# Vector-engine order inside an attention slot: PV row sums and reciprocal issued ahead of the low-half probability eviction

A Trainium2 kernel in raw Bass, reviewed for correctness before it was run.

## The reference

~~~python
import numpy as np
import jax
import jax.numpy as jnp
def _softmax(x, axis=-1):
    return jax.nn.softmax(x, axis=axis)
def _gelu(x):
    return jax.nn.gelu(x, approximate=True)
def _silu(x):
    return jax.nn.silu(x)
def _sigmoid(x):
    return jax.nn.sigmoid(x)
def _layernorm(x, axis=-1, eps=1e-05):
    m = jnp.mean(x, axis=axis, keepdims=True)
    v = jnp.var(x, axis=axis, keepdims=True)
    return (x - m) / jnp.sqrt(v + eps)
def _scatter_add(tgt, idx, src, axis=0):
    return tgt.at[idx].add(src)
def _segment_sum(src, seg, n):
    return jax.ops.segment_sum(src, seg, n)
kernel_name = 'mk_flamingo_gated_d1_seqx_r8_0a4924'
def setup_inputs(seed: int=0):
    np.random.seed(seed)
    _w = jnp.asarray
    def _rec_inputs():
        import jax
        import jax.numpy as jnp
        _rk = jax.random.key(seed)
        x = 7.22e-05 + 1 * jax.random.normal(jax.random.fold_in(_rk, 1), (8, 128, 256), jnp.float32)
        _lenS = 128 - jax.random.randint(jax.random.fold_in(_rk, 7), (8,), 0, max(1, 128 // 4) + 1, jnp.int32)
        _lenS2 = 128 - jax.random.randint(jax.random.fold_in(_rk, 8), (8,), 0, max(1, 128 // 4) + 1, jnp.int32)
        _ctx_512P = jax.random.normal(jax.random.fold_in(_rk, 11), (8, 16, 64), jnp.float32)
        _ctx_512c = jax.random.dirichlet(jax.random.fold_in(_rk, 511), 0.3 * jnp.ones((16,), jnp.float32), (8, 128))
        _ctx_512t = jnp.einsum('bsk,bkd->bsd', _ctx_512c, _ctx_512P)
        _ctx_512t = _ctx_512t * jax.lax.rsqrt(jnp.mean(jnp.square(_ctx_512t)) + 1e-12) * 0.953939
        ctx_512 = -0.000514642 + 1.00011 * (_ctx_512t + 0.3 * jax.random.normal(jax.random.fold_in(_rk, 611), (8, 128, 64), jnp.float32))
        _g = jax.random.normal(jax.random.fold_in(_rk, 9001), (2, 1), jnp.float32)
        _g = jnp.sign(_g) * jnp.maximum(jnp.abs(_g), 1.0) + (_g == 0) * 1.0
        g_xattn = _g[0]
        g_ffn = _g[1]
        return (x, ctx_512, g_xattn, g_ffn)
    x, ctx_512, g_xattn, g_ffn = _rec_inputs()
    def _L0_xattn_setup():
        import jax, jax.numpy as jnp
        import numpy as np
        B, S, H, NH, L = (2, 256, 256, 16, 64)
        HD = H // NH
        key = jax.random.key(seed)
        k1, k2, k3, k4, k5 = jax.random.split(key, 5)
        scale = 0.02
        return {'q': jax.random.normal(k1, (B, S, H), dtype=jnp.float32), 'latent_kv': jax.random.normal(k2, (B, S, L), dtype=jnp.float32), 'Wq': jax.random.normal(k3, (H, H), dtype=jnp.float32) * scale, 'Wkv_expand': jax.random.normal(k4, (2 * H, L), dtype=jnp.float32) * scale, 'Wout': jax.random.normal(k5, (H, H), dtype=jnp.float32) * scale}
    _L0_xattn_all = _L0_xattn_setup()
    _L0_xattn_in = {k: v for k, v in _L0_xattn_all.items() if k in ('Wq', 'Wkv_expand', 'Wout')}
    del _L0_xattn_all
    def _L0_ffn_setup():
        import jax, jax.numpy as jnp
        import numpy as np
        B, T, D = (4, 256, 256)
        E = 8
        K = 2
        F = 1024 // (E // 2)
        key = jax.random.key(seed)
        ks = jax.random.split(key, 5)
        s_in = 1.0 / np.sqrt(D)
        s_mid = 1.0 / np.sqrt(F)
        x = jax.random.normal(ks[0], (B, T, D), dtype=jnp.float32)
        Wr = jax.random.normal(ks[1], (D, E), dtype=jnp.float32) * s_in
        Wg = jax.random.normal(ks[2], (E, D, F), dtype=jnp.float32) * s_in
        Wu = jax.random.normal(ks[3], (E, D, F), dtype=jnp.float32) * s_in
        Wd = jax.random.normal(ks[4], (E, F, D), dtype=jnp.float32) * s_mid
        return {'x': x, 'Wr': Wr, 'Wg': Wg, 'Wu': Wu, 'Wd': Wd}
    _L0_ffn_all = _L0_ffn_setup()
    _L0_ffn_in = {k: v for k, v in _L0_ffn_all.items() if k in ('Wr', 'Wg', 'Wu', 'Wd')}
    del _L0_ffn_all
    return {'x': x, 'ctx_512': ctx_512, 'g_xattn': g_xattn, 'g_ffn': g_ffn, 'L0_xattn_Wq': _L0_xattn_in['Wq'], 'L0_xattn_Wkv_expand': _L0_xattn_in['Wkv_expand'], 'L0_xattn_Wout': _L0_xattn_in['Wout'], 'L0_ffn_Wr': _L0_ffn_in['Wr'], 'L0_ffn_Wg': _L0_ffn_in['Wg'], 'L0_ffn_Wu': _L0_ffn_in['Wu'], 'L0_ffn_Wd': _L0_ffn_in['Wd']}
def reference(x, ctx_512, g_xattn, g_ffn, L0_xattn_Wq, L0_xattn_Wkv_expand, L0_xattn_Wout, L0_ffn_Wr, L0_ffn_Wg, L0_ffn_Wu, L0_ffn_Wd):
    import jax
    import jax.numpy as jnp
    def _L0_xattn_ref(q, latent_kv, Wq, Wkv_expand, Wout):
        import jax, jax.numpy as jnp
        import numpy as np
        B, S, H, NH, L = (2, 256, 256, 16, 64)
        HD = H // NH
        b, sq, _ = q.shape
        sk = latent_kv.shape[1]
        qp = q @ Wq.T
        kv = latent_kv @ Wkv_expand.T
        k, v = jnp.split(kv, 2, axis=-1)
        qh = qp.reshape(b, sq, NH, HD).transpose(0, 2, 1, 3)
        kh = k.reshape(b, sk, NH, HD).transpose(0, 2, 1, 3)
        vh = v.reshape(b, sk, NH, HD).transpose(0, 2, 1, 3)
        inv_sqrt_d = 1.0 / jnp.sqrt(jnp.float32(HD))
        scores = jnp.einsum('bhqd,bhkd->bhqk', qh, kh) * inv_sqrt_d
        causal = jnp.tril(jnp.ones((sq, sk), dtype=bool))
        scores = jnp.where(causal, scores, jnp.finfo(scores.dtype).min)
        attn = jax.nn.softmax(scores, axis=-1)
        out = jnp.einsum('bhqk,bhkd->bhqd', attn, vh)
        out = out.transpose(0, 2, 1, 3).reshape(b, sq, H)
        return out @ Wout.T
    def _L0_ffn_ref(x, Wr, Wg, Wu, Wd):
        import jax, jax.numpy as jnp
        import numpy as np
        B, T, D = (4, 256, 256)
        E = 8
        K = 2
        F = 1024 // (E // 2)
        probs = jax.nn.softmax(x @ Wr, axis=-1)
        topk_w, topk_idx = jax.lax.top_k(probs, K)
        topk_w = topk_w / jnp.sum(topk_w, axis=-1, keepdims=True)
        output = jnp.zeros_like(x)
        for i in range(E):
            sel = topk_idx == i
            w_i = jnp.sum(topk_w * sel.astype(x.dtype), axis=-1, keepdims=True)
            h = jax.nn.silu(x @ Wg[i]) * (x @ Wu[i])
            e_out = h @ Wd[i]
            output = output + w_i * e_out
        return output
    x = x + jnp.tanh(g_xattn[0]) * _L0_xattn_ref(_layernorm(x, axis=-1), ctx_512, L0_xattn_Wq, L0_xattn_Wkv_expand, L0_xattn_Wout)
    x = x + jnp.tanh(g_ffn[0]) * _L0_ffn_ref(_layernorm(x, axis=-1), L0_ffn_Wr, L0_ffn_Wg, L0_ffn_Wu, L0_ffn_Wd)
    return x
_drawn_inputs = setup_inputs
def setup_inputs(seed=0):
    import zlib
    import numpy as np
    out = dict(_drawn_inputs(seed))
    spreads = {}
    factors = {'L0_xattn_Wq': 39.376}
    for name, (base, spread) in spreads.items():
        noise = np.random.default_rng([zlib.crc32(name.encode()), seed]).standard_normal(out[name].shape)
        drawn = base * np.exp(spread * noise) if base else spread * noise
        out[name] = jnp.asarray(drawn.astype(out[name].dtype))
    for name, factor in factors.items():
        out[name] = (out[name] * factor).astype(out[name].dtype)
    return out
~~~

## The kernel before

This version passed the check below.

Parts that the change does not touch are left out, as marked.

~~~python
from contextlib import ExitStack
import concourse.bass as bass
from concourse import mybir
ALU = mybir.AluOpType
ACT = mybir.ActivationFunctionType
AX_X = mybir.AxisListType.X
F32 = mybir.dt.float32
F32R = mybir.dt.float32r
BF16 = mybir.dt.bfloat16
F16 = mybir.dt.float16
U32 = mybir.dt.uint32
P = 128
MASKED = -3.0e38
EPS = 1e-5
def build_gated_block(nc, x, ctxT, g_attn, g_ffn, WqT, WkvT, WoT, Wr, Wgu, Wd, consts, consts16, out):
    NTOK, D = x.shape
    L = ctxT.shape[0]
    NB = NTOK // P
    KC = D // P
    HD = 16
    NH = D // HD
    HPC = P // HD
    E, _, F2 = Wgu.shape
    GH = 4
    GPB = NH // GH
    NG = NB * GPB
    SLOTS = 2 * GPB
    VW = 3 * HD + 2
    BANK = 512
    WPE = KC * F2 + KC * D
    PIECE = 512
    PIECES = WPE // PIECE
    TOPK = 2
    NTILES = TOPK * NB + E - 1
    ROUNDS = (NTILES + 1) // SLOTS
    QSCALE = HD ** -0.5
    PSCALE = 4096.0
    ROUND = 1.5 * 2.0 ** 23
    assert L * 2 == P and D == KC * P and F2 == 2 * D and NB == 8 and E == 8 and (NTILES + 1) % SLOTS == 0
    with ExitStack() as ctx:
        def sb(name, shape, dt=F32):
            return ctx.enter_context(nc.sbuf_tensor(name, shape, dt))
        def sem(name):
            return ctx.enter_context(nc.semaphore(name))
        ps = ctx.enter_context(nc.psum_tensor("ps", [P, 8, BANK], F32))
# ... lines 46 to 51 left out
        W = sb("W", [P, E, 2, WPE], F32R)
# ... lines 53 to 55 left out
        ptl = sb("ptl", [P, 2, BANK], F16)
        attr = sb("attr", [P, D])
        att = sb("att", [P, D])
        rT = sb("rT", [P, 2, 2, KC, P], F32R)
# ... lines 60 to 73 left out
        negm = sb("negm", [P, 2, GH])
        rinv = sb("rinv", [P, HPC])
        gate = sb("gate", [P, 2])
        tg = sb("tg", [P, 2])
# ... lines 78 to 83 left out
        J = NTILES + 1
        tile_expert = sb("tile_expert", [P, J], U32)
        idx = sb("idx", [P, 2, J], U32)
        xnd = nc.dram_tensor("xnd", (NTOK, D), F32, kind="Internal").ap()
        yout = nc.dram_tensor("yout", (TOPK * NTOK + NTILES * P, D), F32, kind="Internal").ap()
# ... lines 89 to 92 left out
        identf = const(P)
        fulls = const(NB).unsqueeze(1).to_broadcast([P, E, NB])
        upto = const(E * E).rearrange("p (e j) -> p e j", e=E)
        falling = const(E)
# ... lines 97 to 103 left out
        NQ = 4 * NTOK
# ... lines 105 to 141 left out
        NA = TOPK * NB * P
# ... lines 143 to 161 left out
        kq_loaded = [sem(f"kq_loaded{u}") for u in range(2)]
        scores_done, negm_done, exp_done, turned, pth_done, ptl_done, pv_done = (
            sem(n) for n in ("scores_done", "negm_done", "exp_done", "turned", "pth_done", "ptl_done", "pv_done"))
        sums_done, att_done, attT_done, attT_hi, attT_lo, oproj_done, x1_done = (
            sem(n) for n in ("sums_done", "att_done", "attT_done", "attT_hi", "attT_lo", "oproj_done", "x1_done"))
        mean2, squares2, eps2, rsum2, rstd2_done, norm2, x2T_done, x2T_hi, x2T_lo = (
            sem(n) for n in ("mean2", "squares2", "eps2", "rsum2", "rstd2_done", "norm2", "x2T_done", "x2T_hi", "x2T_lo"))
# ... lines 169 to 185 left out
        out_v = out.rearrange("(b p) d -> p b d", p=P)
        TURN_LAG, EVICT_LAG, PV_LAG, HALF0_LAG, HALF1_LAG = 1, 2, 3, 5, 7
        ATT_T_LAG, ATT_LO_LAG, OPROJ_LAG, X1_LAG, SQUARES_LAG, POW_LAG = 8, 8, 9, 9, 10, 10
        NORM2_LAG, X2T_LAG, X2T_OUT_LAG = 11, 11, 11
        ROUTER_SLOT = NG + 2
        QUARTER = NTOK // 4
        FILL_P0, FILL_TAIL, FILL_MOE = 12, 12, 10
        TAIL = X2T_OUT_LAG - GPB + 1
        PREFETCHES = 16 * (HPC + 1)
        def due(i, s, lag, step=1, last=NG):
            n = s - lag
            if n % step:
                return False
            return not isinstance(i, int) or 0 <= SLOTS * i + n < last
        def last_lag(lag, i, s):
            early = isinstance(i, int) and i > 0 and s >= (4 if lag == X2T_LAG else 3)
            return lag - 1 if early else lag
        def schedule(eng, body, iterations, tail):
            body(0, range(SLOTS))
# ... lines 205 to 207 left out
        X_LAG, GU_LAG, H_LAG, Y_LAG, SEND_LAG = 0, 1, 2, 3, 7
        def tile_due(i, s, lag):
            return not isinstance(i, int) or 1 <= SLOTS * i + s - lag <= NTILES
        def tile_past(i, s, lag, back):
            return not isinstance(i, int) or SLOTS * i + s - lag > back
        HALF = NTOK // 2
        JOBS = []
# ... lines 215 to 223 left out
        def _(sp):
# ... lines 225 to 240 left out
            def prefetch(u, b):
                for j in range(HPC):
                    rows = slice(HD * j, HD * j + HD)
                    sp.dma_start(f(kbd[rows, u, :, j, :]), f(kT[rows, :, bass.ts(b, P)])).then_inc(kq_loaded[u], 16)
                sp.dma_start(f(qb[:, u, :, :]), f(qT[:, :, bass.ts(b, P)])).then_inc(kq_loaded[u], 16)
# ... lines 246 to 288 left out
            for q in range(2):
                part = slice(q * NB // 2, (q + 1) * NB // 2)
                for k in range(TOPK):
                    sp.dma_start(yk[:, k, part, :], yout_v[k, :, part, :]).then_inc(yk_in[k][q], 16)
            for t in range(NB):
                q, n = t // (NB // 2), t % (NB // 2)
# ... lines 295 to 301 left out
        def _(pool):
# ... lines 303 to 318 left out
            nc.gpsimd.tensor_tensor(wq[:, 1], rawq, f(wq[:, 0]), ALU.subtract).then_inc(wq_split, 1)
            nc.gpsimd.memset(vx[:, :, :, 3 * HD:VW], 1.0).then_inc(ones_set, 1)
            nc.gpsimd.memset(f(kbd[:, 1, :, :, :]), 0.0).then_inc(kbd_zeroed, 1)
            for pair in range(NB // 2):
# ... lines 323 to 325 left out
                pool.wait_ge(v2_done, pair + 1)
                r = vres[:, pair % 2, :].rearrange("p (g d) -> p g d", d=HD)
                v = vx[:, 2 * pair:2 * pair + 2, :, :].rearrange("p b h w -> p (b h) w")
                nc.gpsimd.tensor_tensor(v[:, :, 2 * HD:3 * HD], r, v[:, :, HD:2 * HD],
                                        ALU.subtract).then_inc(v3_done, 1)
            pool.wait_ge(wr_hi, 1)
            nc.gpsimd.tensor_tensor(wr[:, 1], wrr[:, :, :], f(wr[:, 0]), ALU.subtract).then_inc(wr_split, 1)
            def split_piece(e, n, slot, count):
                part = slice(PIECE * n, PIECE * n + PIECE)
                src = stage[:, slot, part]
                hi = W[:, bass.ds(e, 1), 0, part].rearrange("p e w -> p (e w)")
                lo = W[:, bass.ds(e, 1), 1, part].rearrange("p e w -> p (e w)")
                nc.gpsimd.tensor_tensor(hi, src, one[:, :].to_broadcast([P, PIECE]), ALU.mult).then_inc(w_hi, 1)
                pool.wait_ge(w_hi, count)
                nc.gpsimd.tensor_tensor(lo, src, f(hi), ALU.subtract).then_inc(w_split, 1)
            PIECE_SLOTS = {2: (0,), 3: (1,), 4: (2,), 6: (3,), 7: (4, 5)}
            def body(i, slots):
                for s in slots:
                    if due(i, s, last_lag(POW_LAG, i, s), GPB):
                        n = (s - last_lag(POW_LAG, i, s)) // GPB
                        u = n % 2
                        b = 2 * i + n
                        pool.wait_ge(squares2, b + 1)
                        nc.gpsimd.tensor_tensor(mv2[:, u, 1:2], mv2[:, u, 1:2], d_eps, ALU.add).then_inc(eps2, 1)
                        pool.wait_ge(eps2, b + 1)
                        nc.gpsimd.tensor_tensor(mv2[:, u, 1:2], mv2[:, u, 1:2], mhalf[:, 0, :], ALU.pow).then_inc(rsum2, 1)
# ... lines 352 to 391 left out
            for q in range(2):
                t = (q + 1) * NB // 2 - 1
                pool.wait_ge(add0_done, t + 1)
                pool.wait_ge(weighted, q + 1)
                nc.gpsimd.tensor_tensor(xs[:, t, :], xs[:, t, :], ys[:, t, :], ALU.add).then_inc(last_done, 1)
        @block.scalar
        def _(act):
# ... lines 399 to 405 left out
            def second_part(pair):
                act.wait_ge(job_lo, job("v", pair))
                v = vx[:, 2 * pair:2 * pair + 2, :, :].rearrange("p b h w -> p (b h) w")
                nc.scalar.copy(v[:, :, HD:2 * HD], vres[:, pair % 2, :].rearrange("p (g d) -> p g d", d=HD)
                               ).then_inc(v2_done, 1)
            for n, (kind, a, hf) in enumerate(JOBS):
                bank = ps[:, n % 8, :]
                act.wait_ge(job_done, n + 1)
                if kind == "k":
                    op = nc.scalar.copy(kT[:, a, bass.ts(hf, HALF)], bank)
                elif kind == "q":
                    op = nc.scalar.activation(qT[:, a, bass.ts(hf, HALF)], bank, ACT.Copy, scale=QSCALE)
                elif kind == "t":
                    op = nc.scalar.copy(xT[:, 0, :, bass.ts(a, 2 * P)], bank.rearrange("p (c t) -> p c t", c=KC))
                else:
                    v = vx[:, 2 * a:2 * a + 2, :, :].rearrange("p b h w -> p (b h) w")
                    op = nc.scalar.copy(v[:, :, 0:HD], bank.rearrange("p (g d) -> p g d", d=HD))
                op.then_inc(job_hi, 1)
                for pair in range(NB // 2):
# ... lines 425 to 432 left out
            def body(i, slots):
                for s in slots:
                    if due(i, s, EVICT_LAG):
                        n = s - EVICT_LAG
                        act.wait_ge(turned, SLOTS * i + n + 1)
                        if not isinstance(i, int) or SLOTS * i + n >= 2:
                            act.wait_ge(pv_done, SLOTS * i + n - 1)
                        nc.scalar.activation(pth[:, n % 2, :], ps[:, 2 + n % 2, :], ACT.Copy,
                                             scale=PSCALE).then_inc(pth_done, 1)
                    if due(i, s, last_lag(SQUARES_LAG, i, s), GPB):
                        n = (s - last_lag(SQUARES_LAG, i, s)) // GPB
                        act.wait_ge(mean2, 2 * i + n + 1)
                        nc.scalar.activation(junk[:, :], nrm[:, 2 + n % 2, :], ACT.Square, bias=nm2[:, n % 2, :],
                                             accum_out=mv2[:, n % 2, 1:2]).then_inc(squares2, 1)
                    if due(i, s, last_lag(ATT_LO_LAG, i, s), GPB):
                        n = (s - last_lag(ATT_LO_LAG, i, s)) // GPB
                        act.wait_ge(attT_done, 2 * i + n + 1)
                        if not isinstance(i, int) or 2 * i + n >= 1:
                            act.wait_ge(oproj_done, 2 * i + n)
                        nc.scalar.copy(rT[:, 0, 0], ps[:, 6, 0:KC * P].rearrange("p (c t) -> p c t", c=KC)
                                       ).then_inc(attT_hi, 1)
                    if due(i, s, 0):
                        act.wait_ge(negm_done, SLOTS * i + s + 1)
                        if not isinstance(i, int) or i > 0 or s >= 2:
# ... lines 457 to 463 left out
                        op.then_inc(exp_done, 1)
                    if due(i, s, last_lag(X2T_OUT_LAG, i, s), GPB):
                        n = (s - last_lag(X2T_OUT_LAG, i, s)) // GPB
                        act.wait_ge(x2T_done, 2 * i + n + 2)
# ... lines 468 to 517 left out
        def _(dve):
            nc.vector.memset(f(kbd[:, 0, :, :, :]), 0.0).then_inc(kbd_zeroed, 1)
            def statistics(half):
# ... lines 521 to 528 left out
                t = bass.ts(half, NB // 2)
                nc.vector.tensor_scalar(mv[:, t, 1:2], mv[:, t, 1:2], EPS, None, ALU.add).then_inc(eps1, 1)
            def normalise(half):
                dve.wait_ge(rstd1, half + 1)
# ... lines 533 to 536 left out
                                            ALU.subtract, ALU.mult).then_inc(norm1, 1)
            statistics(0)
            dve.wait_ge(wkv_hi, 1)
            nc.vector.tensor_tensor(wkv[L:P, :], rawkv[L:P, :], f(wkv[L:P, :]), ALU.subtract).then_inc(wkv_split, 1)
            normalise(0)
            statistics(1)
            def job_low(n):
                kind, a, hf = JOBS[n]
                bank = ps[:, n % 8, :]
                dve.wait_ge(job_hi, n + 1)
                if kind == "k":
                    half = bass.ts(hf, HALF)
                    op = nc.vector.tensor_tensor(kT[:, KC + a, half], bank, f(kT[:, a, half]), ALU.subtract)
                elif kind == "q":
                    half = bass.ts(hf, HALF)
                    op = nc.vector.scalar_tensor_tensor(qT[:, KC + a, half], bank, QSCALE, f(qT[:, a, half]),
                                                        ALU.mult, ALU.subtract)
                elif kind == "t":
                    op = nc.vector.tensor_tensor(xT[:, 1, :, bass.ts(a, 2 * P)], bank.rearrange("p (c t) -> p c t", c=KC),
                                                 f(xT[:, 0, :, bass.ts(a, 2 * P)]), ALU.subtract)
                else:
                    if a >= 2:
                        dve.wait_ge(v3_done, a - 1)
                    v = vx[:, 2 * a:2 * a + 2, :, :].rearrange("p b h w -> p (b h) w")
                    op = nc.vector.tensor_tensor(vres[:, a % 2, :].rearrange("p (g d) -> p g d", d=HD),
                                                 bank.rearrange("p (g d) -> p g d", d=HD), v[:, :, 0:HD], ALU.subtract)
                op.then_inc(job_lo, 1)
            for n in range(len(JOBS)):
                if n == job("q", 0, 0) - 1:
                    normalise(1)
                job_low(n)
            def normalise2(i, s):
                if due(i, s, last_lag(NORM2_LAG, i, s), GPB):
                    n = (s - last_lag(NORM2_LAG, i, s)) // GPB
                    b, u = 2 * i + n, n % 2
                    dve.wait_ge(rstd2_done, b + 1)
                    if not isinstance(i, int) or b >= 2:
                        dve.wait_ge(x2T_done, b + 1)
                    nc.vector.tensor_scalar(nrm[:, u, :], nrm[:, 2 + u, :], nm2[:, u, :], rstd2[:, u, :],
                                            ALU.add, ALU.mult).then_inc(norm2, 1)
            def body(i, slots):
                for s in slots:
                    if due(i, s, 0):
                        dve.wait_ge(scores_done, SLOTS * i + s + 1)
                        if not isinstance(i, int) or i > 0 or s >= 2:
                            dve.wait_ge(exp_done, SLOTS * i + s - 1)
                        nc.vector.tensor_reduce(negm[:, s % 2, :], ps[:, s % 2, :].rearrange("p (h k) -> p h k", h=GH),
                                                AX_X, ALU.max, negate=True).then_inc(negm_done, 1)
                    if not isinstance(i, int):
                        normalise2(i, s)
                    if due(i, s, EVICT_LAG):
                        n = s - EVICT_LAG
                        dve.wait_ge(pth_done, SLOTS * i + n + 1)
                        if not isinstance(i, int) or SLOTS * i + n >= 2:
                            dve.wait_ge(pv_done, SLOTS * i + n - 1)
                        nc.vector.scalar_tensor_tensor(ptl[:, n % 2, :], ps[:, 2 + n % 2, :], PSCALE,
                                                       pth[:, n % 2, :], ALU.mult, ALU.subtract).then_inc(ptl_done, 1)
                    for part, lag in ((0, HALF0_LAG), (1, HALF1_LAG)):
                        if due(i, s, lag, GPB):
                            n = (s - lag) // GPB
                            half = 2 * (2 * i + n) + part
                            bank = ps[:, 4 + part, :].rearrange("p (h w) -> p h w", w=64)
                            o = slice(P * part, P * part + P)
                            dve.wait_ge(pv_done, GPB * (2 * i + n) + 2 * part + 2)
                            nc.vector.tensor_reduce(attr[:, o].rearrange("p (h d) -> p h d", d=HD),
                                                    bank[:, :, 0:3 * HD].rearrange("p h (c d) -> p h d c", c=3),
                                                    AX_X, ALU.add).then_inc(sums_done, 1)
                            nc.vector.reciprocal(rinv[:, :].unsqueeze(2),
                                                 bank[:, :, 3 * HD:3 * HD + 1]).then_inc(sums_done, 1)
                            dve.wait_ge(sums_done, 2 * half + 2)
                            if not isinstance(i, int) or 2 * i + n >= 1:
                                dve.wait_ge(attT_done, 2 * i + n)
                            nc.vector.tensor_tensor(att[:, o].rearrange("p (h d) -> p h d", d=HD),
                                                    attr[:, o].rearrange("p (h d) -> p h d", d=HD),
                                                    rinv[:, :].unsqueeze(2).to_broadcast([P, HPC, HD]),
                                                    ALU.mult).then_inc(att_done, 1)
                    if isinstance(i, int):
                        normalise2(i, s)
                    if due(i, s, last_lag(ATT_LO_LAG, i, s), GPB):
                        n = (s - last_lag(ATT_LO_LAG, i, s)) // GPB
                        dve.wait_ge(attT_hi, 2 * i + n + 1)
                        if not isinstance(i, int) or 2 * i + n >= 1:
                            dve.wait_ge(oproj_done, 2 * i + n)
                        nc.vector.tensor_tensor(rT[:, 0, 1], ps[:, 6, 0:KC * P].rearrange("p (c t) -> p c t", c=KC),
                                                f(rT[:, 0, 0]), ALU.subtract).then_inc(attT_lo, 1)
                    if due(i, s, last_lag(X1_LAG, i, s), GPB):
                        n = (s - last_lag(X1_LAG, i, s)) // GPB
                        b, u = 2 * i + n, n % 2
                        xb = xs[:, bass.ds(b, 1), :].rearrange("p b d -> p (b d)")
                        dve.wait_ge(oproj_done, b + 1)
                        if isinstance(i, int) and 2 * i + n == 0:
                            dve.wait_ge(tg_set, 1)
                        if not isinstance(i, int) or b >= 2:
                            dve.wait_ge(xn_stored[u], 32 + 32 * (i + n // 2))
                        nc.vector.scalar_tensor_tensor(nrm[:, 2 + u, :], ps[:, 7, 0:D], tg[:, 0:1], xb, ALU.mult, ALU.add,
                                                       accum_out=mv2[:, u, 0:1]).then_inc(x1_done, 1)
                        dve.wait_ge(x1_done, b + 1)
                        nc.vector.tensor_scalar(nm2[:, u, :], mv2[:, u, 0:1], -1.0 / D, None, ALU.mult).then_inc(mean2, 1)
                    if due(i, s, last_lag(X2T_OUT_LAG, i, s), GPB):
                        n = (s - last_lag(X2T_OUT_LAG, i, s)) // GPB
                        b = 2 * i + n
                        dve.wait_ge(x2T_hi, b + 1)
                        nc.vector.tensor_tensor(xT[:, 1, :, bass.ts(b, P)],
                                                ps[:, 6, 0:KC * P].rearrange("p (c t) -> p c t", c=KC),
                                                f(xT[:, 0, :, bass.ts(b, P)]), ALU.subtract).then_inc(x2T_lo, 1)
            schedule(dve, body, NB // 2, TAIL)
            steps = [0]
            def step(ins, running=0):
                steps[0] += 1
                ins.then_inc(rt_step, 1)
                dve.wait_ge(rt_step, steps[0] - running)
            def over_e(ap):
                return ap.unsqueeze(2).to_broadcast([P, NB, E])
            dve.wait_ge(rt_T, 1)
            logits = ps[:, 2, 0:NB * E].rearrange("p (t e) -> p t e", e=E)
            step(nc.vector.tensor_reduce(lmax[:, :], logits, AX_X, ALU.max))
            nc.vector.tensor_tensor(lg[:, :, :], logits, over_e(lmax[:, :]), ALU.subtract).then_inc(rt_exp_in, 1)
            dve.wait_ge(rt_exp, 1)
            step(nc.vector.tensor_reduce(psum_r[:, :], pr[:, :, :], AX_X, ALU.add))
            step(nc.vector.reciprocal(wk[:, 0], psum_r[:, :]))
            step(nc.vector.tensor_tensor(pr[:, :, :], pr[:, :, :], over_e(wk[:, 0]), ALU.mult))
            for k in range(TOPK):
                if k > 0:
                    step(nc.vector.scalar_tensor_tensor(pr[:, :, :], choice[:, 0], -4.0, pr[:, :, :], ALU.mult, ALU.add))
                    step(nc.vector.tensor_reduce(wk[:, k], pr[:, :, :], AX_X, ALU.max))
                step(nc.vector.tensor_tensor(order[:, :, :], pr[:, :, :], over_e(wk[:, k]), ALU.is_equal))
                step(nc.vector.tensor_tensor(order[:, :, :], order[:, :, :], falling.unsqueeze(1).to_broadcast([P, NB, E]),
                                             ALU.mult))
                step(nc.vector.tensor_reduce(lmax[:, :], order[:, :, :], AX_X, ALU.max))
                step(nc.vector.tensor_tensor(choice[:, k], order[:, :, :], over_e(lmax[:, :]), ALU.is_equal))
            nc.vector.tensor_tensor(chosen[:, :, :], choice[:, 0], choice[:, 1], ALU.add).then_inc(chosen_set, 1)
            step(nc.vector.tensor_tensor(psum_r[:, :], wk[:, 0], wk[:, 1], ALU.add))
            step(nc.vector.reciprocal(psum_r[:, :], psum_r[:, :]))
            step(nc.vector.tensor_scalar(psum_r[:, :], psum_r[:, :], tg[:, 1:2], None, ALU.mult))
            step(nc.vector.tensor_tensor(wk, wk, psum_r[:, :].unsqueeze(1).to_broadcast([P, TOPK, NB]), ALU.mult))
            def over_k(ap):
                return ap.unsqueeze(1).to_broadcast([P, TOPK, NB, E])
            dve.wait_ge(counted, 1)
            count = ps[:, 3, NB * E:NB * E + E].unsqueeze(2).to_broadcast([P, E, NB])
            step(nc.vector.tensor_tensor(picked, choice, over_k(ps[:, 3, 0:NB * E].rearrange("p (t e) -> p t e", e=E)),
                                         ALU.mult), 1)
            step(nc.vector.tensor_tensor(full, count, fulls, ALU.is_gt), 1)
            step(nc.vector.tensor_reduce(rank_k.rearrange("p (k t) -> p k t", k=TOPK), picked, AX_X, ALU.add), 1)
            step(nc.vector.tensor_reduce(ntiles, full, AX_X, ALU.add), 1)
            step(nc.vector.tensor_scalar(over, rank_k, -(P - 1) / 2, 1.0 / P, ALU.add, ALU.mult), 1)
            step(nc.vector.tensor_tensor(cum, ntiles.unsqueeze(1).to_broadcast([P, E, E]), upto, ALU.mult), 1)
            step(nc.vector.tensor_scalar(over, over, ROUND, None, ALU.add), 1)
            step(nc.vector.tensor_reduce(cum_end, cum, AX_X, ALU.add), 1)
            step(nc.vector.tensor_scalar(nfull, over, -ROUND, None, ALU.add), 1)
            step(nc.vector.tensor_tensor(cum_start, cum_end, ntiles, ALU.subtract), 1)
            nc.vector.scalar_tensor_tensor(place, nfull, -float(P), rank_k, ALU.mult, ALU.add).then_inc(place_set, 1)
            dve.wait_ge(place_set, 1)
            nc.vector.tensor_tensor(at_place[:, 0:NB, :], place[:, 0:NB].unsqueeze(2).to_broadcast([P, NB, P]),
                                    col_no.unsqueeze(1).to_broadcast([P, NB, P]), ALU.is_equal
                                    ).then_inc(sorted_in, 1)
            dve.wait_ge(rt_step, steps[0])
            step(nc.vector.tensor_tensor(picked.rearrange("p k t e -> p (k t) e"), choice.rearrange("p k t e -> p (k t) e"),
                                         cum_start.unsqueeze(1).to_broadcast([P, TOPK * NB, E]), ALU.mult))
            step(nc.vector.tensor_reduce(tile_k.rearrange("p (k t) -> p k t", k=TOPK), picked, AX_X, ALU.add))
            step(nc.vector.tensor_tensor(tile_k, tile_k, nfull, ALU.add))
            step(nc.vector.tensor_tensor(in_tile, tile_k.unsqueeze(2).to_broadcast([P, TOPK * NB, J]),
                                         tile_no.unsqueeze(1).to_broadcast([P, TOPK * NB, J]), ALU.is_equal))
            nc.vector.tensor_scalar(at_tile[:, :, 0, :], in_tile, part_no, None, ALU.mult).then_inc(sorted_in, 1)
            nc.vector.tensor_tensor(at_tile[:, :, 1, :], in_tile, block_no.unsqueeze(2).to_broadcast([P, TOPK * NB, J]),
                                    ALU.mult).then_inc(sorted_in, 1)
            step(nc.vector.tensor_tensor(past, cum_end.unsqueeze(1).to_broadcast([P, J, E]),
                                         tile_no.unsqueeze(2).to_broadcast([P, J, E]), ALU.is_le))
            step(nc.vector.tensor_reduce(tile_e, past, AX_X, ALU.add))
            nc.vector.tensor_scalar(tile_expert[:, :], tile_e, float(E - 1), None, ALU.min).then_inc(experts_set, 1)
            dve.wait_ge(sorted_out, 1)
            part, blk = ps[:, 2, 0:J], ps[:, 2, J:2 * J]
            step(nc.vector.tensor_copy(v1, part))
            step(nc.vector.scalar_tensor_tensor(v1, blk, float(P), v1, ALU.mult, ALU.add))
            step(nc.vector.tensor_scalar(c0, v1, float(P + NTOK), -float(NTOK), ALU.is_ge, ALU.mult))
            step(nc.vector.scalar_tensor_tensor(c0, v1, -float(P), c0, ALU.add, ALU.add))
            nc.vector.tensor_scalar(idx[:, 0, :], c0, 0.0, None, ALU.max).then_inc(idx_set, 1)
            step(nc.vector.scalar_tensor_tensor(e0, v1, 0.0, empty_row, ALU.is_equal, ALU.mult))
            nc.vector.scalar_tensor_tensor(idx[:, 1, :], v1, -float(P), e0, ALU.add, ALU.add).then_inc(idx_set, 1)
            def moe(i, slots):
                for s in slots:
# ... lines 717 to 740 left out
            for q in range(2):
                half = range(q * NB // 2, (q + 1) * NB // 2)
                for k in range(TOPK):
                    dve.wait_ge(yk_in[k][q], 16)
                    for t in half[:len(half) - k]:
                        if k == 1:
                            dve.wait_ge(add0_done, t + 1)
                        nc.vector.scalar_tensor_tensor(xs[:, t, :], yk[:, k, t, :], wk[:, k, t:t + 1], xs[:, t, :],
                                                       ALU.mult, ALU.add).then_inc((add0_done, add1_done)[k], 1)
        @block.tensor
        def _(pe):
            def mm3(out_, a_hi, a_lo, b_hi, b_lo, first, last):
                nc.tensor.matmul(out_, a_hi, b_hi, start=first, stop=False)
                nc.tensor.matmul(out_, a_hi, b_lo, start=False, stop=False)
                return nc.tensor.matmul(out_, a_lo, b_hi, start=False, stop=last)
            def keep_clock_up(bank, products):
                for _ in range(products):
                    nc.tensor.matmul(bank, identb, cst16[:, 0:BANK], start=True, stop=True)
            for n, (kind, a, hf) in enumerate(JOBS):
                bank = ps[:, n % 8, :]
                half = bass.ts(hf, HALF)
                if n == 0:
# ... lines 763 to 767 left out
                if kind == "k":
                    w = wkv[:, a * P:(a + 1) * P]
                    nc.tensor.matmul(bank, w, cT[:, 0, half], start=True, stop=False)
                    mm = nc.tensor.matmul(bank, w, cT[:, 1, half], start=False, stop=True)
                elif kind == "v":
                    for u in range(2):
                        o = bank[:, D * u:D * u + D]
                        tok = bass.ts(2 * a + u, P)
                        nc.tensor.matmul(o, cT[:, 0, tok], wkv[:, D:2 * D], start=True, stop=False)
                        mm = nc.tensor.matmul(o, cT[:, 1, tok], wkv[:, D:2 * D], start=False, stop=True)
                elif kind == "t":
                    pe.wait_ge(in_const, 32)
                    pe.wait_ge(norm1, 2 * a + 2)
                    for u in range(2):
                        for c in range(KC):
                            mm = nc.tensor.transpose(bank[:, 2 * P * c + P * u:2 * P * c + P * u + P],
                                                     nrm[:, (2 * a + u) % 4, c * P:(c + 1) * P], identf)
                else:
                    pe.wait_ge(wq_split, 1)
                    if a == 0 and hf == 1:
                        keep_clock_up(bank, FILL_P0)
                    pe.wait_ge(job_lo, job("t", 2 * hf + 1))
                    for c in range(KC):
                        m = slice(a * P, (a + 1) * P)
                        mm = mm3(bank, wq[:, 0, c, m], wq[:, 1, c, m], xT[:, 0, c, half], xT[:, 1, c, half],
                                 c == 0, c == KC - 1)
                mm.then_inc(job_done, 1)
# ... lines 795 to 798 left out
            def body(i, slots):
                for s in slots:
                    if due(i, s, 0):
                        u, g = s // GPB, s % GPB
                        c, j0 = g // 2, GH * (g % 2)
                        if g == 0:
                            pe.wait_ge(kq_loaded[u], PREFETCHES * (i + 1))
                        if not isinstance(i, int) or i > 0 or s >= 2:
                            pe.wait_ge(exp_done, SLOTS * i + s - 1)
                        bank = ps[:, s % 2, :]
                        def keys(part):
                            return kbd[:, u, KC * part + c, j0:j0 + GH, :].rearrange("p h k -> p (h k)")
                        nc.tensor.matmul(bank.rearrange("p (h k) -> p h k", h=GH), identb,
                                         mask.unsqueeze(1).to_broadcast([P, GH, P]),
                                         start=True, stop=False)
                        mm3(bank, qb[:, u, c, :], qb[:, u, KC + c, :], keys(0), keys(1), False, True
                            ).then_inc(scores_done, 1)
                    if due(i, s, TURN_LAG):
                        n = s - TURN_LAG
                        pe.wait_ge(exp_done, SLOTS * i + n + 1)
# ... lines 819 to 823 left out
                        mm.then_inc(turned, 1)
                    if due(i, s, PV_LAG):
                        n = s - PV_LAG
                        g = n % GPB
                        b = 2 * i + n // GPB
                        pe.wait_ge(ptl_done, SLOTS * i + n + 1)
                        if g % 2 == 0 and (not isinstance(i, int) or 2 * i + n // GPB >= 1):
                            pe.wait_ge(sums_done, 4 * (b - 1) + g + 2)
                        for j in range(GH):
                            hh = GH * (g % 2) + j
                            o = ps[:, 4 + g // 2, 64 * hh:64 * hh + 3 * HD + 1]
                            v = vx[:, bass.ds(b, 1), GH * g + j, 0:3 * HD + 1].rearrange("p b w -> p (b w)")
                            nc.tensor.matmul(o, pth[:, n % 2, j * P:(j + 1) * P], v, start=True, stop=False)
                            mm = nc.tensor.matmul(o, ptl[:, n % 2, j * P:(j + 1) * P], v, start=False, stop=True)
                        mm.then_inc(pv_done, 1)
                    if due(i, s, last_lag(ATT_T_LAG, i, s), GPB):
                        n = (s - last_lag(ATT_T_LAG, i, s)) // GPB
                        b = 2 * i + n
# ... lines 842 to 846 left out
                        mm.then_inc(attT_done, 1)
                    if due(i, s, last_lag(OPROJ_LAG, i, s), GPB):
                        n = (s - last_lag(OPROJ_LAG, i, s)) // GPB
                        b = 2 * i + n
# ... lines 851 to 857 left out
                        if isinstance(i, int) and b == NB - 1:
                            keep_clock_up(ps[:, 3, :], FILL_TAIL)
                    if due(i, s, last_lag(X2T_LAG, i, s), GPB):
                        n = (s - last_lag(X2T_LAG, i, s)) // GPB
                        b, u = 2 * i + n, n % 2
# ... lines 863 to 902 left out
            M = TOPK * NB
# ... lines 904 to 911 left out
            def tile_experts(i, first, end):
                at = slice(SLOTS * i + first, SLOTS * i + end) if isinstance(i, int) else \
                    bass.ds(SLOTS * i + first, end - first)
                _, values = nc.values_load_multi_w_load_instructions(
# ... lines 916 to 918 left out
            def moe(i, slots):
# ... lines 920 to 923 left out
                for s in slots:
# ... lines 925 to 931 left out
                    if tile_due(i, s, GU_LAG):
# ... lines 933 to 937 left out
                        for c in range(KC):
                            def w(part):
                                return W[:, bass.ds(e, 1), part, c * F2:(c + 1) * F2].rearrange("p e w -> p (e w)")
                            tok = slice(n * P, n * P + P)
                            mm = mm3(ps[:, 2 + n, :], xT[:, 0, c, tok], xT[:, 1, c, tok], w(0), w(1), c == 0, c == KC - 1)
                        mm.then_inc(gu_done, 1)
# ... lines 944 to 951 left out
                    if tile_due(i, s, Y_LAG):
# ... lines 953 to 957 left out
                        for c in range(KC):
                            def w(part):
                                at = KC * F2 + c * D
                                return W[:, bass.ds(e, 1), part, at:at + D].rearrange("p e w -> p (e w)")
                            mm = mm3(ps[:, 6 + n, 0:D], rT[:, n, 0, c, :], rT[:, n, 1, c, :], w(0), w(1),
                                     c == 0, c == KC - 1)
                        mm.then_inc(y_done, 1)
            schedule(pe, moe, ROUNDS, Y_LAG)
def kernel(x, ctx_512, g_xattn, g_ffn, L0_xattn_Wq, L0_xattn_Wkv_expand, L0_xattn_Wout, L0_ffn_Wr, L0_ffn_Wg,
# ... lines 967 to 972 left out
    B, S, D = x.shape
# ... lines 974 to 985 left out
    T, E = B * S, L0_ffn_Wr.shape[1]
    NB, K = T // P, 2
    J = K * NB + E
# ... lines 989 to 1004 left out
    args = [nc.dram_tensor(n, a.shape, mybir.dt.from_np(a.dtype), kind="ExternalInput").ap() for n, a in arrays.items()]
    out = nc.dram_tensor("out", (B * S, D), mybir.dt.float32, kind="ExternalOutput").ap()
# ... lines 1007 to 1010 left out
~~~

## The change

The attention pipeline's Vector body summed the PV output of a half block, took the reciprocal of its row sum, and then waited for both before scaling. The change issues the sum and the reciprocal before the `ptl` eviction of the same slot and leaves the scaling after it. The eviction then fills the time that the wait on `sums_done` used to cost, and PSUM banks 4 and 5 are released to the PE earlier.

~~~diff
--- before.py
+++ after.py
@@ -583,8 +583,19 @@
                         nc.vector.tensor_reduce(negm[:, s % 2, :], ps[:, s % 2, :].rearrange("p (h k) -> p h k", h=GH),
                                                 AX_X, ALU.max, negate=True).then_inc(negm_done, 1)
                     if not isinstance(i, int):
                         normalise2(i, s)
+                    for part, lag in ((0, HALF0_LAG), (1, HALF1_LAG)):
+                        if due(i, s, lag, GPB):
+                            n = (s - lag) // GPB
+                            bank = ps[:, 4 + part, :].rearrange("p (h w) -> p h w", w=64)
+                            o = slice(P * part, P * part + P)
+                            dve.wait_ge(pv_done, GPB * (2 * i + n) + 2 * part + 2)
+                            nc.vector.tensor_reduce(attr[:, o].rearrange("p (h d) -> p h d", d=HD),
+                                                    bank[:, :, 0:3 * HD].rearrange("p h (c d) -> p h d c", c=3),
+                                                    AX_X, ALU.add).then_inc(sums_done, 1)
+                            nc.vector.reciprocal(rinv[:, :].unsqueeze(2),
+                                                 bank[:, :, 3 * HD:3 * HD + 1]).then_inc(sums_done, 1)
                     if due(i, s, EVICT_LAG):
                         n = s - EVICT_LAG
                         dve.wait_ge(pth_done, SLOTS * i + n + 1)
                         if not isinstance(i, int) or SLOTS * i + n >= 2:
@@ -594,16 +605,9 @@
                     for part, lag in ((0, HALF0_LAG), (1, HALF1_LAG)):
                         if due(i, s, lag, GPB):
                             n = (s - lag) // GPB
                             half = 2 * (2 * i + n) + part
-                            bank = ps[:, 4 + part, :].rearrange("p (h w) -> p h w", w=64)
                             o = slice(P * part, P * part + P)
-                            dve.wait_ge(pv_done, GPB * (2 * i + n) + 2 * part + 2)
-                            nc.vector.tensor_reduce(attr[:, o].rearrange("p (h d) -> p h d", d=HD),
-                                                    bank[:, :, 0:3 * HD].rearrange("p h (c d) -> p h d c", c=3),
-                                                    AX_X, ALU.add).then_inc(sums_done, 1)
-                            nc.vector.reciprocal(rinv[:, :].unsqueeze(2),
-                                                 bank[:, :, 3 * HD:3 * HD + 1]).then_inc(sums_done, 1)
                             dve.wait_ge(sums_done, 2 * half + 2)
                             if not isinstance(i, int) or 2 * i + n >= 1:
                                 dve.wait_ge(attT_done, 2 * i + n)
                             nc.vector.tensor_tensor(att[:, o].rearrange("p (h d) -> p h d", d=HD),
~~~

## The check

The check is the build for the chip, then a run in the instruction-level simulator with its race detector on. The run must end, and the outputs must be finite and agree with the reference within bounds. The ways it can end:

A. it passes
B. a data race: two accesses to the same memory (SBUF, PSUM or DRAM) that nothing orders, a PSUM bank conflict among them
C. a semaphore race: a wait that different increments can meet, or an increment or clear that is not ordered with a wait and can change what the wait sees
D. deadlock or hang: instructions wait on each other for ever, whether the build finds the cycle, the simulator stops, or the run times out
E. NaN or inf turns up in an output or on the way
F. wrong values: finite, but they differ from the reference by more than the check allows
G. a read of memory that was never written or still holds another tile's data, or an access out of bounds
H. the build refuses the kernel: no space, an operand or instruction that the hardware rules do not allow, or a check of the builder such as low-precision accumulation
I. the chip stops the program with an error

## The review, before the run

**Deadlock from the new position.** The moved code waits for `pv_done >= GPB * (2 * i + n) + 2 * part + 2`.
- Slot 5 of trip i: the moved wait needs 8i+2. The eviction (n = 3) already needed `SLOTS * i + n - 1` = 8i+2.
- Slot 7: both need 8i+4.
- Slot 1 of a loop trip: both need 8i-2.
- Tail slot 1 (i = 4): both need 30. In tail slot 3 no eviction is due.

Each PV product counted needs only `ptl` evictions from earlier slots. At slot 5 the last one needed is PV of group 1, whose `ptl` came in slot 3. At slot 7 it is group 3, evicted in slot 5. The DVE never waits for a `ptl` that it has yet to issue, so this is closed.

**PSUM banks 4 and 5.** The PE writes them and the DVE reads them after `pv_done`. The PE's next writes wait for `sums_done` at `4 * (b - 1) + g + 2`, which is both increments of that half. The earlier read does not weaken this.

**`sums_done` counts.** There are two increments per half, all from the DVE in program order. Lags 5 and 7 with step 4 fall on s = 1, 5 and s = 3, 7, so two halves never share a slot. The wait `2 * half + 2` is met only by this half's pair.

**`ptl`, `pth` and banks 2 and 3.** `sums_done` no longer implies that the same slot's `ptl` is finished. The PV products wait for `ptl_done` themselves. ACT rewrites `pth` after `pv_done`, which implies that the DVE's read is over. The turn's wait is not shown, but it must cover `ptl` of n-2 before PV of n-2 has run; that it rests on `sums_done` is unlikely. The router slot (tail slot 2) follows PV of group 31, which waits for `ptl_done` 32.

**`att`.** Its write still waits for `attT_done` and still follows `ptl`; unchanged.

**`attr` and `rinv` read after write.** The scaling keeps `dve.wait_ge(sums_done, 2 * half + 2)`. The Trainium skill's VectorE page says a back-to-back dependence on one engine is not made safe by the drain. The wait is kept, and outside tail slot 3 an eviction now sits in between as well.

**`rinv` write after read.** This is the place that deserves the least trust. `rinv` is a single buffer, and the reciprocal of half 1 overwrites what the scaling of half 0 read.
- Half 1 to the next block's half 0: the DVE waits for `attT_hi` in the slot between, which goes back through the transposes to `att_done`.
- Half 0 to half 1, b >= 1: X1 of block b-1 follows the scaling in the same slot, and `dve.wait_ge(x1_done, b + 1)` completes it.
- Block 0: X1 is not due in slot 5. Before the change, slot 7's `pth_done` wait reached back to `exp` of group 6, then `negm` of group 6, which follows the scaling. The reciprocal now precedes that wait. `scores_done` 8, `exp_done` 6 and `pv_done` 4 reach only slot-5 work issued before the scaling.

What remains for block 0 is Vector program order: scaling, `negm` 6, `ptl` 4, `negm` 7, reduce, reciprocal. The Trainium skill's PSUM page calls the VectorE queue strict FIFO, and four Vector instructions separate the read from the write. The value cannot be overwritten early. Only a detector that demands a semaphore for a same-engine write after read would object. The earlier version has no wait written for this reuse either.

**`attr` reuse.** Each half is rewritten four slots later, behind the `attT_hi` wait.

**Python names, shapes, numerics.** `bank` is defined in the first loop and not used in the second. `n` and `o` are defined again there, and `half` is defined there. Operands and arithmetic are identical, so values cannot change. No instruction form is new, and all the operands of the moved instructions span the full partitions.

Chances: A 0.75, B 0.17, C 0.01, D 0.03, E 0.005, F 0.015, G 0.01, H 0.005, I 0.005.

Forecast: A

## The result

The version failed with a data race.

~~~text
RaceCondition: Single-core race (core 0)
WRITE(rinv) without proper synchronization with prior op READ(rinv) which is DVE instruction #57, but this WRITE is only synchronized with DVE instructions through #56.
Prior Instruction I-1379 : DVE TensorTensor wait:S[sums_done]>=2 out=[dt.float32@att_set:[[256, 128], [1, 128]]] in=[dt.float32@attr_set:[[256, 128], [1, 128]], dt.float32@rinv_set:[[8, 128], [1, 8], [0, 16]]] op=AluOpType.mult  update:S[att_done]++1
Current Instruction I-1391 : DVE Reciprocal out=[dt.float32@rinv_set:[[8, 128], [1, 8]]] in=[dt.float32@ps_set+2608:[[4096, 128], [64, 8]]]  update:S[sums_done]++1
~~~

## The repair

A later version passed the same check. Against the failing version:

~~~diff
--- before.py
+++ after.py
@@ -583,18 +583,20 @@
                         nc.vector.tensor_reduce(negm[:, s % 2, :], ps[:, s % 2, :].rearrange("p (h k) -> p h k", h=GH),
                                                 AX_X, ALU.max, negate=True).then_inc(negm_done, 1)
                     if not isinstance(i, int):
                         normalise2(i, s)
                     for part, lag in ((0, HALF0_LAG), (1, HALF1_LAG)):
                         if due(i, s, lag, GPB):
                             n = (s - lag) // GPB
                             bank = ps[:, 4 + part, :].rearrange("p (h w) -> p h w", w=64)
                             o = slice(P * part, P * part + P)
+                            if not isinstance(i, int) or 4 * i + 2 * n + part > 0:
+                                dve.wait_ge(att_done, 4 * i + 2 * n + part)
                             dve.wait_ge(pv_done, GPB * (2 * i + n) + 2 * part + 2)
                             nc.vector.tensor_reduce(attr[:, o].rearrange("p (h d) -> p h d", d=HD),
                                                     bank[:, :, 0:3 * HD].rearrange("p h (c d) -> p h d c", c=3),
                                                     AX_X, ALU.add).then_inc(sums_done, 1)
                             nc.vector.reciprocal(rinv[:, :].unsqueeze(2),
                                                  bank[:, :, 3 * HD:3 * HD + 1]).then_inc(sums_done, 1)
                     if due(i, s, EVICT_LAG):
                         n = s - EVICT_LAG
                         dve.wait_ge(pth_done, SLOTS * i + n + 1)
~~~

## Why

**Which accesses.** The READ is the scaling of block 0, half 0. It waits for `sums_done` >= 2, which is `2 * half + 2` with half = 0, and it writes `att` at offset 0, which is part 0. The WRITE is a reciprocal whose PSUM input starts at 2608 = 5 * 512 + 48. That is bank 5, column `3 * HD`, so it is part 1. `rinv` is one buffer for both halves. The pair is the scaling in slot 5 and the reciprocal in slot 7 of the first trip.

**What the reciprocal has behind it after the change.** Before it in slot 7 the DVE waits for:
- `scores_done` >= 8
- `exp_done` >= 6
- `pv_done` >= 4

The exponentials counted by `exp_done` 6 need `negm_done` 6, which is the maximum of slot 5. `pv_done` 4 needs `ptl_done` 4, the eviction with n = 3 in slot 5. `scores_done` 8 comes from the PE's slot 7, which has passed these same waits and, in the lines shown, no later DVE result.

The new slot-5 order is maximum, sum, reciprocal, eviction, scaling. The furthest DVE instruction that any wait proves finished is the eviction directly in front of the scaling. This agrees with the message: the READ is #57 and the WRITE is ordered only through #56. That #56 is this eviction is inferred, since the tool prints only the number.

Program order on the DVE stands between the two, but the detector does not accept it as ordering.

**Why the version before passed.** There the slot-7 eviction (n = 5) came first, with `dve.wait_ge(pth_done, SLOTS * i + n + 1)`, that is 6. ACT issues that `pth` in its slot 7, after its slot-6 exponential has waited for `negm_done` 7. The DVE raises that count in slot 6, after the scaling. So a wait meant for `pth` also ordered `rinv`. Moving the reciprocal above the eviction took this cover away. The chain is read from the code, and the pass agrees with it.

**Why only block 0.**
- In loop trips, X1 of the previous block follows the half-0 scaling in slots 1 and 5, and `dve.wait_ge(x1_done, b + 1)` waits for a later DVE increment. The same holds in tail slot 1.
- From half 1 to the next half 0, the wait for `attT_hi` goes back through the transposes to `att_done` (the PE's wait for `att_done` must be in the lines left out).
- In the first trip neither is due between slots 5 and 7.

**The repair.** The two added lines wait for `att_done >= 4 * i + 2 * n + part`, the index of the half. Each scaling adds one to `att_done`, so the wait means that the scaling of every earlier half has completed. For block 0, half 1 it asks for 1, which is the READ's own increment. The guard only skips the wait for 0 at the very first half.

This is a real ordering on the reader's completion, so it cures the race instead of hiding it. It cannot hang: the awaited scaling was issued two slots earlier on the same queue. It stands before the sum, although only the reciprocal writes `rinv`, and it adds a wait to halves that were already ordered. The new instruction order itself is kept. The waits for `pv_done` and `sums_done` are left as they were.

**Not settled.** The failing run shows only its first report. The repaired version passes with this one wait added, so the check objects to nothing else there. Whether a wait for block 0 alone would do was not run.

## On a chip

Harm on a chip is unlikely, and probably only the checker objects: the PSUM page of the Trainium skill gives the VectorE queue as strict FIFO, and the code puts four Vector instructions between the read of `rinv` and its overwrite. No measurement shown covers a write after a read on one engine, so this is not proved.

## The review in hindsight

The review named the buffer, the block and the two instructions, showed that the change removed the chain through `pth_done`, and then forecast A with 0.17 on B.

"What remains for block 0 is Vector program order" and "Only a detector that demands a semaphore for a same-engine write after read would object." are both true. The step that went wrong is the weight put on them: the forecast took it as likely, unchecked, that the detector accepts program order on one engine as ordering. The support given was "The earlier version has no wait written for this reuse either." That was no evidence: by the review's own chain, the earlier version was ordered through `pth_done`, `negm_done` and the ACT queue, so its pass did not test bare program order for this pair.

The code pointed the other way. `dve.wait_ge(x1_done, b + 1)` and `dve.wait_ge(sums_done, 2 * half + 2)` make the DVE wait for its own increments. Those guard reads after writes, but they show that the kernel does not lean on queue order there. The review itself demanded a chain of waits for every other reuse of `rinv` and relaxed that for one pair. Holding that pair to the same standard gives B.

The argument from FIFO order was a fair one about the chip, but the question was the check.

## What to carry to other kernels

When an instruction moves ahead of a wait, list every reuse that the wait ordered in passing, on single buffers above all, and look for another chain for each. Work out the first trip separately, because later stages that carry such chains may not yet be due there. The race detector in this check reported a write after a read on one engine although program order separated the two, so give the reuse a wait on the reader's own increment.
